# A change to a kernel

A Trainium2 kernel in raw Bass. Each change is traced through the code before it is run; then its result is given, and at the end why.

## The inputs

The reference program's inputs, by name, type and shape:

~~~text
x: float32 [8, 256, 1024]
ctx_4096: float32 [8, 256, 1024]
mask_1x1xSxS2_bk0: bool [1, 1, 256, 256]
g_xattn: float32 [1]
g_ffn: float32 [1]
L0_xattn_Wq: float32 [1024, 4096]
L0_xattn_Wk: float32 [1024, 1024]
L0_xattn_Wv: float32 [1024, 1024]
L0_xattn_Wo: float32 [4096, 1024]
L0_ffn_W_base: float32 [1024, 1024]
L0_ffn_b_base: float32 [1024]
L0_ffn_W_gate: float32 [8, 1024]
L0_ffn_W_thr: float32 [1, 1024]
L0_ffn_b_thr: float32 [1]
L0_ffn_A: float32 [8, 16, 1024]
L0_ffn_B: float32 [8, 1024, 16]
~~~

## The kernel

This version passes the check below. Parts that the changes do not touch are left out, as marked.

~~~python
import concourse.bass as bass
from concourse import mybir
from contextlib import ExitStack
F32 = mybir.dt.float32
F32R = mybir.dt.float32r
F16 = mybir.dt.float16
U8 = mybir.dt.uint8
ALU = mybir.AluOpType
ACT = mybir.ActivationFunctionType
AX = mybir.AxisListType.X
P = 128
NB, S, D = 8, 256, 1024
HQ, HK, DH = 32, 8, 128
GQ = HQ // HK
ROWS = NB * S
PAIR = 2 * S
NP = ROWS // PAIR
TP = PAIR // P
DC = D // P
# ... lines 20 to 31 left out
HS = 16.0
BS = 8.0
PAIRS_PER_HALF = 2
# ... lines 35 to 40 stand in the diff
        return
    eng.wait_ge(sem, value)
def build(nc, x, ctx, mask, g_xattn, g_ffn, wq, wk, wv, wo, w_base, b_base, w_gate, w_thr, b_thr, a_dn, b_up,
          tables, out):
    x_rows = x.rearrange("b s d -> (b s) d")
    ctx_rows = ctx.rearrange("b s d -> (b s) d")
# ... lines 47 to 49 left out
    v_scr = nc.dram_tensor("v_scr", (HK, NP, P, TP * 2 * DH), F16, kind="Internal").ap()
    xn_scr = nc.dram_tensor("xn_scr", (NP, P, 2 * DC * PAIR), F16, kind="Internal").ap()
    x1_scr = nc.dram_tensor("x1_scr", (ROWS, D), F32, kind="Internal").ap()
    with ExitStack() as whole:
        def sem(name):
            return whole.enter_context(nc.semaphore(name))
        def sb(stack, name, shape, dt):
            return stack.enter_context(nc.sbuf_tensor(name, shape, dt))
        bank = [whole.enter_context(nc.psum_tensor(f"bank{i}", [P, 512], F32)) for i in range(8)]
        tab = sb(whole, "tab", [P, 2 * S + P], F32)
        cos_k, sin_k, ident = tab[:, 0:S], tab[:, S:2 * S], tab[:, 2 * S:2 * S + P]
        cos_q = sb(whole, "cos_q", [P, S], F32)
        sin_q = sb(whole, "sin_q", [P, S], F32)
# ... lines 63 to 68 left out
        ph1 = ExitStack()
        wk_hi = sb(ph1, "wk_hi", [P, DC, D], F16)
        wk_lo = sb(ph1, "wk_lo", [P, DC, D], F16)
        ctx_raw = sb(ph1, "ctx_raw", [P, TP, D], F32)
        x_raw = sb(ph1, "x_raw", [P, TP, D], F32)
        wv_hi = sb(ph1, "wv_hi", [P, DC, D], F16)
        wv_lo = sb(ph1, "wv_lo", [P, DC, D], F16)
        ct_hi = sb(ph1, "ct_hi", [P, DC, PAIR], F16)
        ct_lo = sb(ph1, "ct_lo", [P, DC, PAIR], F16)
        xst = sb(ph1, "xst", [P, 2, DC, PAIR], F16)
        NST1 = 3
# ... lines 80 to 86 stand in the diff
        mask_u8 = sb(ph1, "mask_u8", [P, 2, S], U8)
        mask_f = sb(ph1, "mask_f", [P, 2, S], F32)
        row_any = sb(ph1, "row_any", [P, 2, 2], F32)
        row_wide = sb(ph1, "row_wide", [P, 2, P], F32)
        ones_w = sb(ph1, "ones_w", [P, P], F32)
        ph1.close()
        ph2 = ExitStack()
        xn = sb(ph2, "xn", [P, PAIRS_PER_HALF, 2, DC, PAIR], F16)
# ... lines 95 to 97 left out
        q_s = sb(ph2, "q_s", [P, 2, PAIR], F16)
        qa = sb(ph2, "qa", [P, PAIR], F32)
        qb = sb(ph2, "qb", [P, PAIR], F32)
# ... lines 101 to 111 left out
        wq_s, wo_s = (wq_even, wq_odd), (wo_even, wo_odd)
# ... lines 113 to 121 left out
        stats3 = sb(ph3, "stats3", [P, 2, 12], F32)
        mv3 = sb(ph3, "mv3", [P, 2, 16], F32)
        thr_bias = sb(ph3, "thr_bias", [P, 8], F32)
        sb(ph3, "gap_small", [P, 1600], F32)
        NX = 4
        x1t = sb(ph3, "x1t", [P, NX, D], F32)
# ... lines 128 to 135 left out
        xn2 = sb(ph3, "xn2", [P, 2, D], F32)
# ... lines 137 to 149 left out
        ctx_in = [sem(f"ctx_in{t}") for t in range(TP)]
        x_in = [sem(f"x_in{t}") for t in range(TP)]
        wst1_in = [sem(f"wst1_in{t}") for t in range(NST1)]
        wk_hi_set = sem("wk_hi_set")
        wk_lo_set = sem("wk_lo_set")
        wv_hi_set = sem("wv_hi_set")
        wv_scaled = sem("wv_scaled")
        wv_lo_set = sem("wv_lo_set")
        tr_done = sem("tr_done")
# ... lines 159 to 162 left out
        kr_a = sem("kr_a")
        kr_read = sem("kr_read")
        k_roped = sem("k_roped")
        k_hi = sem("k_hi")
        k_lo = sem("k_lo")
        v_hi = sem("v_hi")
        v_lo = sem("v_lo")
        ln1_stat = sem("ln1_stat")
        ln1_rstd = sem("ln1_rstd")
        ln1 = sem("ln1")
        mhalf_set = sem("mhalf_set")
        k_out = [sem("k_out0"), sem("k_out1")]
        v_out = sem("v_out")
        xn_out = sem("xn_out")
        wst2_in = [sem("wst2_in0"), sem("wst2_in1")]
        w_hi = sem("w_hi")
        w_lo = sem("w_lo")
        kv_in = [sem("kv_in0"), sem("kv_in1")]
        xn_in = [sem("xn_in0"), sem("xn_in1")]
        y_in = [sem("y_in0"), sem("y_in1")]
        y_out = [sem("y_out0"), sem("y_out1")]
        q_done = sem("q_done")
        q_a = sem("q_a")
        q_read = sem("q_read")
        q_roped = sem("q_roped")
        q_hi = sem("q_hi")
        q_lo = sem("q_lo")
        logits_done = sem("logits_done")
# ... lines 191 to 217 left out
        ln3_stat = sem("ln3_stat")
        ln3_rstd = sem("ln3_rstd")
        ln3 = sem("ln3")
# ... lines 221 to 233 left out
        NTR1 = 2 * DC * NP
        def transposes(more):
            order = []
# ... lines 237 to 246 stand in the diff
        def weight_banks():
            n = 0
            for f in range(2):
# ... lines 250 to 264 left out
        def _(sp):
            sp.dma_start(tab[:, :], tables).then_inc(tab_in, 16)
            for t in range(TP):
                sp.dma_start(ctx_raw[:, t, :], ctx_rows[t * P:(t + 1) * P, :]).then_inc(ctx_in[t], 16)
# ... lines 269 to 293 stand in the diff
                sp.dma_start(k_scr[g, q, :, :], kst[:, g % 2, :, :].rearrange("p a t -> p (a t)")
                             ).then_inc(k_out[g % 2], 16)
            def store_xn(q, more):
                sp.wait_ge(tr_lo, after_bank(q, more, "x", 7))
                sp.dma_start(xn_scr[q, :, :], xst[:, :, :, :].rearrange("p a c t -> p (a c t)")).then_inc(xn_out, 16)
            def store_v(q):
# ... lines 300 to 310 stand in the diff
                            sp.wait_ge(tr_done, after_bank(q, True, "x", 7))
                            sp.dma_start(x_raw[:, r, :], x_rows[bass.ds(q * PAIR + PAIR + r * P, P), :]
                                         ).then_inc(x_in[r], 16)
                    if more_ctx:
                        sp.wait_ge(tr_done, after_bank(q, True, "ctx", 2 * t + 1))
                        sp.dma_start(ctx_raw[:, t, :], ctx_rows[bass.ds(q * PAIR + 2 * PAIR + t * P, P), :]
                                     ).then_inc(ctx_in[t], 16)
                store_xn(q, True)
                store_v(q)
            pair_io(0, True)
            with sp.Fori(1, NP - 2) as q:
                pair_io(q, True)
# ... lines 323 to 328 stand in the diff
                if j < 4:
                    src = wq[2 * j * P:(2 * j + 2) * P, bass.ds(g * GQ * DH, GQ * DH)].rearrange(
                        "(c p) n -> p c n", p=P)
                    dst = wst2[:, j % 2, :].rearrange("p (c n) -> p c n", c=2)
                else:
                    src = wo[bass.ds(g * GQ * DH + (j - 4) * DH, P), :]
                    dst = wst2[:, j % 2, :]
                sp.dma_start(dst, src).then_inc(wst2_in[j % 2], 16)
# ... lines 337 to 341 left out
            def load_xn(b, half):
                sp.dma_start(xn[:, b, :, :, :].rearrange("p a c t -> p (a c t)"),
                             xn_scr[half * PAIRS_PER_HALF + b, :, :]).then_inc(xn_in[b], 16)
# ... lines 345 to 347 left out
            def load_y(b, half):
                sp.dma_start(y[:, b, :, :], y_rows(x_rows, b, half)).then_inc(y_in[b], 16)
            def store_y(b, half):
                sp.dma_start(y_rows(x1_scr, b, half), y[:, b, :, :]).then_inc(y_out[b], 16)
            sp.wait_ge(k_done, HK * NP)
# ... lines 353 to 383 stand in the diff
                    if turn and u == 5:
                        sp.wait_ge(q_done, 8 * it + 4)
                        load_xn(0, 1)
                    if isinstance(it, int) and it == HK:
                        if u == 1:
                            sp.wait_ge(q_done, 8 * it)
                            load_xn(1, 1)
                            for k in range(2):
                                sp.wait_ge(y_added[k], 8 * it - LAG)
# ... lines 393 to 396 left out
                        if u == 5:
                            for k in range(2):
                                sp.wait_ge(y_added[k], 8 * it)
# ... lines 400 to 414 left out
            def load_x1(i, slot):
                sp.dma_start(x1t[:, slot, :], x1_scr[bass.ds(i * P, P), :]).then_inc(x1_in[slot], 16)
            sp.wait_ge(w_lo, 8 * NIT)
            sp.wait_ge(q_done, NSTEP - GQ)
# ... lines 419 to 422 left out
            sp.wait_ge(q_done, NSTEP)
# ... lines 424 to 454 left out
        def _(pool):
            nc.gpsimd.memset(mhalf[:, :], -0.5).then_inc(mhalf_set, 1)
            pool.wait_ge(mhalf_set, 1)
# ... lines 458 to 477 stand in the diff
                    pool.wait_ge(exp_done, 2 * s + b + 1)
                    e_b = e_t[:, b, :, :].rearrange("p k t -> p (k t)")
                    nc.gpsimd.tensor_tensor(e_b, e_b, mask_t[:, :], ALU.mult).then_inc(masked, 1)
                    pool.wait_ge(masked, 2 * s + b + 1)
                    at_least(pool, esum_lo, s)
# ... lines 483 to 495 left out
            def biased(i, u):
                pool.wait_ge(ln3, i + 1)
                nc.gpsimd.tensor_tensor(x1t[:, u, :], x1t[:, u, :], bias_row[:, :], ALU.add).then_inc(x1_biased, 1)
# ... lines 499 to 507 left out
        def _(act):
            act.wait_ge(g_in, 32)
            nc.scalar.activation(gates[:, 2:4], gates[:, 0:2], ACT.Tanh).then_inc(tanh_g, 1)
            def bank_hi(n, par, dst):
                act.wait_ge(tr_done, n + 1)
                src = bank[par][:, :]
                if len(dst.shape) == 3:
                    src = src.rearrange("p (a b) -> p a b", a=dst.shape[1])
                nc.scalar.activation(dst, src, ACT.Copy).then_inc(tr_hi, 1)
# ... lines 517 to 530 stand in the diff
                    at_least(act, q_done, 8 * it if not isinstance(it, int) or it > 0 else 0)
                    dst = wq_s[par][:, 0, 2 * j:2 * j + 2, :].rearrange("p c n -> p (c n)")
                else:
# ... lines 534 to 547 stand in the diff
                        t, f = divmod(m, 2)
                        if kind == "ctx":
                            act.wait_ge(v_done, 2 * TP * q + 2 * (t + 1))
                            bank_hi(DC + 16 * q + k, k % 2, ct_hi[:, 4 * f:4 * f + 4, t * P:(t + 1) * P])
                        else:
                            at_least(act, xn_out, 16 * q)
                            bank_hi(DC + 16 * q + k, k % 2, xst[:, 0, m, :])
                    if v == 2 * TP:
                        continue
                    if not more:
                        split_piece(v, v, 0, 0)
                    t, f = divmod(v, 2)
                    act.wait_ge(v_done, 2 * TP * q + v + 1)
                    at_least(act, v_out, 16 * q)
                    nc.scalar.activation(vst[:, 4 * f:4 * f + 4, t, 0, :],
                                         bank[4 + v % 2][:, :].rearrange("p (g d) -> p g d", g=4),
                                         ACT.Copy, scale=VS / WS).then_inc(v_hi, 1)
            pair(0, True)
# ... lines 566 to 581 stand in the diff
            def steps(it, par, first=False, last=False):
                for u in range(SPI):
                    s = SPI * it + u
                    for b in range(2):
                        act.wait_ge(logits_done, 2 * s + b + 1)
# ... lines 587 to 593 left out
                        nc.scalar.activation(e_b, e_b, ACT.Exp, scale=MAX_ATTN).then_inc(exp_done, 1)
                    if first and u == GQ:
                        act.wait_ge(xn_out, 16 * NP)
# ... lines 597 to 603 stand in the diff
                    at_least(act, den_done, s)
                    nc.scalar.activation(esum_r[:, 0, :], esum[:, :], ACT.Copy).then_inc(esum_hi, 1)
                    if not (last and u == SPI - 1):
                        q_high(s + 1)
                    for b in range(2):
                        act.wait_ge(weighted, 2 * s + b + 1)
                        at_least(act, av_done, s)
                        nc.scalar.activation(w_s[:, 0, b, :, :], e_t[:, b, :, :], ACT.Copy).then_inc(p_hi, 1)
# ... lines 612 to 617 left out
            def bank3_hi(n, dst, src, scale=1.0):
                act.wait_ge(tr3_done, n + 1)
                nc.scalar.activation(dst, src, ACT.Copy, scale=scale).then_inc(tr3_hi, 1)
            act.wait_ge(q_done, NSTEP)
# ... lines 622 to 630 left out
            def tile(i, par, more):
# ... lines 632 to 640 left out
                nc.scalar.activation(hwt[:, 0, :], bank[7][:, 0:P], ACT.Copy).then_inc(hwt_hi, 1)
# ... lines 642 to 649 left out
        def _(dve):
# ... lines 651 to 657 left out
            def bank_lo(n, par, dst, hi):
                dve.wait_ge(tr_hi, n + 1)
                src = bank[par][:, :]
                if len(dst.shape) == 3:
                    src = src.rearrange("p (a b) -> p a b", a=dst.shape[1])
                nc.vector.tensor_tensor(dst, src, hi, ALU.subtract).then_inc(tr_lo, 1)
            for m in range(DC):
# ... lines 665 to 676 stand in the diff
                    hi, lo = (wq_s[par][:, k, 2 * j:2 * j + 2, :].rearrange("p c n -> p (c n)") for k in range(2))
                else:
                    hi, lo = (wo_s[par][:, k, j - 4, :] for k in range(2))
                nc.vector.scalar_tensor_tensor(lo, wst2[:, j % 2, :], WS, hi, ALU.mult, ALU.subtract
                                               ).then_inc(w_lo, 1)
# ... lines 682 to 688 left out
            def masks_and_gates():
# ... lines 690 to 692 left out
                link(nc.vector.tensor_tensor(cos_q[:, :], bank[7][:, 0:S], cos_k, ALU.mult))
                link(nc.vector.tensor_tensor(sin_q[:, :], bank[7][:, 0:S], sin_k, ALU.mult))
                dve.wait_ge(tanh_g, 1)
# ... lines 696 to 702 stand in the diff
                groups = st.rearrange("p (g k) -> p g k", k=3)
                dve.wait_ge(stat, 8 * n + 1)
                nc.vector.tensor_reduce(m[:, 1:2], groups[:, :, 1], AX, ALU.add).then_inc(stat, 1)
                dve.wait_ge(stat, 8 * n + 2)
                nc.vector.tensor_scalar(m[:, 0:1], m[:, 1:2], 0.25, None, ALU.mult).then_inc(stat, 1)
                dve.wait_ge(stat, 8 * n + 3)
                nc.vector.tensor_scalar(m[:, 4:8], groups[:, :, 1], m[:, 0:1], None, ALU.subtract).then_inc(stat, 1)
                dve.wait_ge(stat, 8 * n + 4)
                nc.vector.scalar_tensor_tensor(m[:, 8:12], m[:, 4:8], D / 4.0, m[:, 4:8], ALU.mult, ALU.mult
                                               ).then_inc(stat, 1)
                dve.wait_ge(stat, 8 * n + 5)
                nc.vector.tensor_tensor(m[:, 12:16], m[:, 8:12], groups[:, :, 2], ALU.add).then_inc(stat, 1)
                dve.wait_ge(stat, 8 * n + 6)
# ... lines 716 to 726 stand in the diff
                half = [P // 2, 2, S]
                lo, hi = slice(0, P // 2), slice(P // 2, P)
                nc.vector.tensor_tensor(ra[:, :].rearrange(two, b=2), src[:, :].rearrange(two, b=2),
                                        cos.unsqueeze(1).broadcast_to(wide), ALU.mult).then_inc(a_set, 1)
                nc.vector.tensor_tensor(rb[lo, :].rearrange(two, b=2), src[hi, :].rearrange(two, b=2),
                                        sin[hi, :].unsqueeze(1).broadcast_to(half), ALU.mult)
                nc.vector.tensor_tensor(rb[hi, :].rearrange(two, b=2), src[lo, :].rearrange(two, b=2),
                                        sin[lo, :].unsqueeze(1).broadcast_to(half), ALU.mult).then_inc(b_set, 1)
# ... lines 735 to 753 stand in the diff
                        t, f = divmod(m, 2)
                        cols = (slice(None), slice(4 * f, 4 * f + 4), slice(t * P, (t + 1) * P))
                        if kind == "ctx":
                            bank_lo(DC + 16 * q + k, k % 2, ct_lo[cols], ct_hi[cols])
                        else:
                            bank_lo(DC + 16 * q + k, k % 2, xst[:, 1, m, :], xst[:, 0, m, :])
                    if v == 2 * TP:
                        continue
                    if not more:
                        split_piece(v, v, 0)
                    t, f = divmod(v, 2)
                    dve.wait_ge(v_hi, 2 * TP * q + v + 1)
                    nc.vector.scalar_tensor_tensor(
                        vst[:, 4 * f:4 * f + 4, t, 1, :], bank[4 + v % 2][:, :].rearrange("p (g d) -> p g d", g=4),
                        VS / WS, vst[:, 4 * f:4 * f + 4, t, 0, :], ALU.mult, ALU.subtract).then_inc(v_lo, 1)
            pair(0, True)
            masks_and_gates()
# ... lines 771 to 783 stand in the diff
                                               o_s[:, pb, ph, 0, :], ALU.mult, ALU.subtract).then_inc(o_lo, 1)
            def add_y(s, yb, t, k, half):
                dve.wait_ge(y_done[k], s - LAG + 1)
                dve.wait_ge(y_in[yb], 16 * (1 + half))
# ... lines 788 to 795 stand in the diff
                    b_now, h = divmod(u, GQ)
                    lagged = not (first and u < GQ)
                    half = it // HK if b_now == 1 else ((it - 1) // HK if lagged else 0)
                    if not last:
                        split_piece(8 * it + 8 + u, u, 1 - par)
# ... lines 801 to 824 left out
                    for b in range(2):
                        dve.wait_ge(p_hi, 2 * s + b + 1)
                        nc.vector.tensor_tensor(w_s[:, 1, b, :, :], e_t[:, b, :, :], w_s[:, 0, b, :, :],
                                                ALU.subtract).then_inc(p_lo, 1)
# ... lines 829 to 834 left out
            steps(NIT - 1, 1, last=True)
            o_low(NSTEP - 1, PAIRS_PER_HALF - 1, GQ - 1)
# ... lines 837 to 843 stand in the diff
            banks = list(weight_banks())
            def banks_beside(k):
                for i in beside(k):
                    n, hi, lo, src, scale = banks[i]
                    bank3_lo(n, lo, hi, src, scale)
# ... lines 849 to 864 left out
            def output(i, slot, par):
# ... lines 866 to 868 left out
                for f in range(2):
                    dve.wait_ge(ffn_done, 2 * i + f + 1)
                    cols = slice(512 * f, 512 * f + 512)
                    nc.vector.scalar_tensor_tensor(out_t[:, par, cols], bank[2 * par + f][:, :], gates[:, 5:6],
                                                   x1t[:, slot, cols], ALU.mult, ALU.add).then_inc(out_set, 1)
# ... lines 874 to 927 left out
        def _(pe):
            mm = nc.tensor.matmul
            def three(dst, st_hi, st_lo, mv_hi, mv_lo, start, stop):
                mm(dst, st_hi, mv_hi, start=start, stop=False)
                mm(dst, st_hi, mv_lo, start=False, stop=False)
                return mm(dst, st_lo, mv_hi, start=False, stop=stop)
            def transpose4(done, dst, srcs):
                for k, src in enumerate(srcs):
                    i = nc.tensor.transpose(dst[:, k * P:(k + 1) * P], src, ident)
                i.then_inc(done, 1)
# ... lines 938 to 941 left out
            for m in range(DC):
                t, f = divmod(m, 2)
                pe.wait_ge(ctx_in[t], 16)
                ctx_bank(m, m % 2, t, f)
            def mask_banks():
# ... lines 947 to 950 left out
                                                mask_f[:, k, c * P:(c + 1) * P], ident)
                i.then_inc(mask_tr, 1)
# ... lines 953 to 962 stand in the diff
                    for c in range(DC):
                        w = slice(g * DH, (g + 1) * DH)
                        i = three(bank[2 + g % 2][:, :], wk_hi[:, c, w], wk_lo[:, c, w], ct_hi[:, c, :],
                                  ct_lo[:, c, :], c == 0, c == DC - 1)
# ... lines 967 to 972 stand in the diff
                        t, f = divmod(m, 2)
                        n = DC + 16 * q + k
                        if kind == "ctx":
                            pe.wait_ge(ctx_in[t], 16 * (q + 2))
                            ctx_bank(n, k % 2, t, f)
                        else:
                            pe.wait_ge(tr_lo, n - 1)
                            transpose4(tr_done, bank[k % 2], [x_raw[:, t, m * P:(m + 1) * P] for t in range(TP)])
                    if v == 2 * TP:
                        continue
                    t, f = divmod(v, 2)
                    if v < 2:
                        pe.wait_ge(wv_lo_set, 4 + 4 * v)
                    at_least(pe, v_lo, 2 * TP * q + max(v - 1, 0))
                    for c in range(DC):
                        r, w = slice(t * P, (t + 1) * P), slice(f * 512, (f + 1) * 512)
                        i = three(bank[4 + v % 2][:, :], ct_hi[:, c, r], ct_lo[:, c, r], wv_hi[:, c, w],
                                  wv_lo[:, c, w], c == 0, c == DC - 1)
                    i.then_inc(v_done, 1)
            pair(0, True)
            mask_banks()
# ... lines 994 to 1008 stand in the diff
                    pe.wait_ge(p_hi, 2 * p + b + 1)
                    pe.wait_ge(p_lo, 2 * p + b + 1)
# ... lines 1011 to 1015 left out
            def wo_part(s, ob, par, t, k):
                at_least(pe, y_added[k], s - LAG)
                rows, cols = slice(t * P, (t + 1) * P), slice(512 * k, 512 * k + 512)
                for h in range(GQ):
# ... lines 1020 to 1030 stand in the diff
            pe.wait_ge(ones_set, 1)
            def steps(it, par, first=False, last=False):
                for u in range(SPI):
                    s = SPI * it + u
# ... lines 1035 to 1037 left out
                    if h == 0:
                        pe.wait_ge(kv_in[b_now], 32 * (it + 1))
                    pe.wait_ge(q_hi, s + 1)
                    pe.wait_ge(q_lo, s + 1)
                    for b in range(2):
# ... lines 1043 to 1048 left out
                        i.then_inc(logits_done, 1)
# ... lines 1050 to 1052 left out
                    if not ends:
                        if nu == 0:
                            pe.wait_ge(w_lo, 8 * it + 8 + 4)
                        if nh == 0:
                            pe.wait_ge(xn_in[nb], 16 * (1 + ((it + 1) // HK if nu == 0 else it // HK)))
# ... lines 1058 to 1063 left out
                    if lagged:
                        if h == 0:
                            pe.wait_ge(w_lo, 8 * (it + 1) if b_now == 1 else 8 * it)
# ... lines 1067 to 1110 left out
            def xt_banks(i, par):
                pe.wait_ge(ln3, i + 1)
# ... lines 1113 to 1119 left out
            def tile(i, par, more):
# ... lines 1121 to 1128 left out
                for f in range(2):
                    at_least(pe, out_set, 2 * i - 3 + f if not (isinstance(i, int) and i < 2) else 0)
                    cols = slice(512 * f, 512 * f + 512)
# ... lines 1132 to 1139 left out
                for f in range(2):
                    cols = slice(512 * f, 512 * f + 512)
# ... lines 1142 to 1162 left out
def kernel(**inputs):
# ... lines 1164 to 1168 left out
    def give(name, a):
        arrays[name] = a
        args.append(nc.dram_tensor(name, a.shape, mybir.dt.from_np(a.dtype), kind="ExternalInput").ap())
# ... lines 1172 to 1178 left out
~~~

## The check

Each version is built for the chip and then run in the instruction-level simulator with its race detector on. The run must end, and the outputs must be finite and agree with the reference within bounds. A version can fail by a data race, a semaphore race, a deadlock, NaN or inf, wrong values, a read of memory that it has not written, or a refusal by the build. The simulator fills memory that was never written with NaN and refuses most reads of bytes that still belong to an earlier tile.

## Change 1, to the kernel above

~~~diff
--- before.py
+++ after.py
@@ -35,6 +35,7 @@
 NIT = 2 * HK
 SPI = PAIRS_PER_HALF * GQ
 NSTEP = NIT * SPI
+FIRST_Q = 2 * TP - 1
 LAG = GQ
 def at_least(eng, sem, value):
     if isinstance(value, int) and value <= 0:
@@ -80,7 +81,7 @@
         wst1 = sb(ph1, "wst1", [P, NST1, D], F32)
         kst = sb(ph1, "kst", [P, 2, 2, PAIR], F16)
         vst = sb(ph1, "vst", [P, HK, TP, 2, DH], F16)
-        ka = sb(ph1, "ka", [P, PAIR], F32)
+        ka = sb(ph1, "ka", [P, 2, PAIR], F32)
         kb = sb(ph1, "kb", [P, PAIR], F32)
         stats = sb(ph1, "stats", [P, TP, 12], F32)
         mv = sb(ph1, "mv", [P, TP, 16], F32)
@@ -237,10 +238,16 @@
             for v in range(2 * TP):
                 if more and v >= 2:
                     order.append((v, "ctx", v - 2))
-                order.append((v, "x", v))
+                order.append((v if more else v // 2, "x", v))
             if more:
                 order += [(2 * TP, "ctx", 6), (2 * TP, "ctx", 7)]
             return list(enumerate(order))
+        def first_pieces(g):
+            return [range(3, 5), range(5, 7), range(7, 9), range(9, 11), range(11, 13), range(13, 14), range(14, 15),
+                    range(15, 16)][g]
+        def norm_slots(q):
+            first = isinstance(q, int) and q == 0
+            return [(3 + t if first else 2 * t, t) for t in range(TP)]
         def after_bank(q, more, kind, which):
             return DC + 16 * q + 1 + [k for k, (_, a, b) in transposes(more) if (a, b) == (kind, which)][0]
         NTR3W = 2 * DC + DC + 2
@@ -269,25 +276,21 @@
             sp.dma_start(mask_u8[:, :, :], mask_rows).then_inc(mask_in, 16)
             sp.dma_start(gates[:, 0:1], g_xattn.partition_broadcast(P)).then_inc(g_in, 16)
             sp.dma_start(gates[:, 1:2], g_ffn.partition_broadcast(P)).then_inc(g_in, 16)
-            def load_w(n, src):
+            def load_w(n):
                 f, j = divmod(n % 8, 4)
                 if n >= NST1:
                     if n - NST1 < 8:
                         sp.wait_ge(wk_lo_set, n - NST1 + 1)
                     else:
                         sp.wait_ge(wv_lo_set, n - NST1 - 8 + 1)
-                sp.dma_start(wst1[:, n % NST1, :].rearrange("p (c n) -> p c n", c=2),
-                             src[2 * j * P:(2 * j + 2) * P, f * 512:(f + 1) * 512].rearrange(
-                                 "(c p) n -> p c n", p=P)).then_inc(wst1_in[n % NST1], 16)
+                if n < 8:
+                    src, c = wk[:, n * DH:(n + 1) * DH], DC
+                else:
+                    src, c = wv[2 * j * P:(2 * j + 2) * P, f * 512:(f + 1) * 512], 2
+                sp.dma_start(wst1[:, n % NST1, :].rearrange("p (c n) -> p c n", c=c),
+                             src.rearrange("(c p) n -> p c n", p=P)).then_inc(wst1_in[n % NST1], 16)
             for n in range(8):
-                load_w(n, wk)
-            for n in range(8, 8 + NST1):
-                load_w(n, wv)
-            for t in range(TP):
-                sp.dma_start(x_raw[:, t, :], x_rows[t * P:(t + 1) * P, :]).then_inc(x_in[t], 16)
-            for t in range(TP):
-                sp.wait_ge(tr_done, 2 * (t + 1))
-                sp.dma_start(ctx_raw[:, t, :], ctx_rows[PAIR + t * P:PAIR + (t + 1) * P, :]).then_inc(ctx_in[t], 16)
+                load_w(n)
             def store_k(q, g):
                 sp.wait_ge(k_hi, q * HK + g + 1)
                 sp.wait_ge(k_lo, q * HK + g + 1)
@@ -300,11 +303,20 @@
                 sp.wait_ge(v_lo, (q + 1) * 2 * TP)
                 sp.dma_start(v_scr[:, q, :, :].rearrange("g p n -> p g n"),
                              vst[:, :, :, :, :].rearrange("p g t a d -> p g (t a d)")).then_inc(v_out, 16)
+            def load_first(t):
+                sp.dma_start(x_raw[:, t, :], x_rows[t * P:(t + 1) * P, :]).then_inc(x_in[t], 16)
+                load_w(8 + 2 * t)
+                load_w(9 + 2 * t)
+                if t == TP - 1:
+                    sp.wait_ge(tr_done, DC)
+                    for r in range(TP):
+                        sp.dma_start(ctx_raw[:, r, :], ctx_rows[PAIR + r * P:PAIR + (r + 1) * P, :]
+                                     ).then_inc(ctx_in[r], 16)
             def pair_io(q, more_ctx):
                 for g in range(HK):
                     store_k(q, g)
-                    if isinstance(q, int) and q == 0 and 8 + NST1 + g < 16:
-                        load_w(8 + NST1 + g, wv)
+                    if isinstance(q, int) and q == 0 and g < TP:
+                        load_first(g)
                 for t in range(TP):
                     if t == TP - 1:
                         for r in range(TP):
@@ -323,6 +335,11 @@
             pair_io(NP - 2, False)
             for g in range(HK):
                 store_k(NP - 1, g)
+            sp.wait_ge(v_out, 16 * (NP - 1))
+            def store_v_tile(t):
+                sp.wait_ge(v_lo, (NP - 1) * 2 * TP + 2 * (t + 1))
+                sp.dma_start(v_scr[:, NP - 1, :, t * 2 * DH:(t + 1) * 2 * DH].rearrange("g p n -> p g n"),
+                             vst[:, :, t, :, :].rearrange("p g a d -> p g (a d)")).then_inc(v_out, 16)
             def load_piece(n_first, n, g):
                 j = n_first
                 at_least(sp, w_lo, n - 1)
@@ -353,31 +370,40 @@
             sp.wait_ge(xn_out, 32)
             for b in range(PAIRS_PER_HALF):
                 load_xn(b, 0)
-            for j in range(8):
-                load_piece(j, j, 0)
+                for j in range(2 * b, 2 * b + 2):
+                    load_piece(j, j, 0)
+            store_v_tile(0)
+            load_piece(4, 4, 0)
+            store_xn(NP - 1, False)
             sp.wait_ge(tr_done, NTR1)
             for k in range(2):
                 sp.wait_ge(k_out[k], 16 * HK * NP // 2)
-            sp.wait_ge(v_out, 16 * (NP - 1))
             load_kv(0, 0, 0)
-            store_v(NP - 1)
+            store_v_tile(1)
+            load_piece(5, 5, 0)
             load_kv(1, 0, 0)
-            store_xn(NP - 1, False)
+            load_piece(6, 6, 0)
+            store_v_tile(2)
+            for n in range(7, 9):
+                load_piece(n % 8, n, n // 8)
+            store_v_tile(3)
+            load_piece(1, 9, 1)
             sp.wait_ge(v_done, 2 * TP * NP)
             load_y(0, 0)
-            load_y(1, 0)
-            sp.wait_ge(xn_out, 16 * NP)
-            sp.wait_ge(v_out, 16 * NP)
             def loads(it, half, g, turn=False, last=False):
                 for u in range(SPI):
-                    if not last:
+                    if not last and not (isinstance(it, int) and it == 0 and u < 2):
                         load_piece(u, 8 * it + 8 + u, (g + 1) if not turn else 0)
+                    if isinstance(it, int) and it == 0 and u == 4:
+                        load_y(1, 0)
                     if u == 1 and not (isinstance(it, int) and it == 0):
                         sp.wait_ge(av_done, 8 * it)
                         load_kv(1, g, half)
                     if u == 5 and not last:
                         sp.wait_ge(av_done, 8 * it + 4)
                         if turn:
+                            sp.wait_ge(xn_out, 16 * NP)
+                            sp.wait_ge(v_out, 16 * (NP - 1 + TP))
                             load_kv(0, 0, 1)
                         else:
                             load_kv(0, g + 1, half)
@@ -458,20 +484,31 @@
             def inverse_std(stat, rstd, n, m):
                 pool.wait_ge(stat, 8 * n + 8)
                 nc.gpsimd.tensor_tensor(m[:, 3:4], m[:, 2:3], mhalf[:, :], ALU.pow).then_inc(rstd, 1)
-            for n in range(8):
-                f, j = divmod(n, 4)
-                w = wst1[:, (8 + n) % NST1, :]
+            def wv_low(n):
+                f, j = divmod(n - 8, 4)
+                w = wst1[:, n % NST1, :]
                 cols = (slice(None), slice(2 * j, 2 * j + 2), slice(f * 512, (f + 1) * 512))
-                pool.wait_ge(wv_hi_set, n + 1)
+                pool.wait_ge(wv_hi_set, n - 7)
                 nc.gpsimd.tensor_scalar(w, w, WS, 1.0, ALU.mult, ALU.mult).then_inc(wv_scaled, 1)
-                pool.wait_ge(wv_scaled, n + 1)
+                pool.wait_ge(wv_scaled, n - 7)
                 nc.gpsimd.tensor_tensor(wv_lo[cols], w.rearrange("p (c n) -> p c n", c=2), wv_hi[cols], ALU.subtract
                                         ).then_inc(wv_lo_set, 1)
-                if n % 2 == 1:
-                    inverse_std(ln1_stat, ln1_rstd, n // 2, mv[:, n // 2, :])
+            def pair(q):
+                for g in range(HK):
+                    for slot, t in norm_slots(q):
+                        if slot == g:
+                            inverse_std(ln1_stat, ln1_rstd, TP * q + t, mv[:, t, :])
+                    pool.wait_ge(k_hi, HK * q + g + 1)
+                    at_least(pool, k_out[g % 2], 16 * (4 * q + g // 2))
+                    nc.gpsimd.tensor_tensor(kst[:, g % 2, 1, :], ka[:, g % 2, :], kst[:, g % 2, 0, :], ALU.subtract
+                                            ).then_inc(k_lo, 1)
+                    if isinstance(q, int) and q == 0:
+                        for n in first_pieces(g):
+                            if n >= 8:
+                                wv_low(n)
+            pair(0)
             with pool.Fori(1, NP) as q:
-                for t in range(TP):
-                    inverse_std(ln1_stat, ln1_rstd, TP * q + t, mv[:, t, :])
+                pair(q)
             pool.wait_ge(setup_dve, 11)
             def step(s):
                 for b in range(2):
@@ -517,14 +554,17 @@
             for m in range(DC):
                 t, f = divmod(m, 2)
                 bank_hi(m, m % 2, ct_hi[:, 4 * f:4 * f + 4, t * P:(t + 1) * P])
-            def split_w1(n, dst, done):
+            def split_w1(n):
                 f, j = divmod(n % 8, 4)
                 act.wait_ge(wst1_in[n % NST1], 16 * (n // NST1 + 1))
-                nc.scalar.activation(dst[:, 2 * j:2 * j + 2, f * 512:(f + 1) * 512],
-                                     wst1[:, n % NST1, :].rearrange("p (c n) -> p c n", c=2),
+                if n < 8:
+                    dst, c, done = wk_hi[:, :, n * DH:(n + 1) * DH], DC, wk_hi_set
+                else:
+                    dst, c, done = wv_hi[:, 2 * j:2 * j + 2, f * 512:(f + 1) * 512], 2, wv_hi_set
+                nc.scalar.activation(dst, wst1[:, n % NST1, :].rearrange("p (c n) -> p c n", c=c),
                                      ACT.Copy, scale=WS).then_inc(done, 1)
-            for n in range(8):
-                split_w1(n, wk_hi, wk_hi_set)
+            for n in range(NST1):
+                split_w1(n)
             def split_piece(n, j, par, it):
                 act.wait_ge(wst2_in[j % 2], 16 * (n // 2 + 1))
                 if j < 4:
@@ -534,14 +574,21 @@
                     at_least(act, y_done[1], 8 * it if not isinstance(it, int) or it > 0 else 0)
                     dst = wo_s[par][:, 0, j - 4, :]
                 nc.scalar.activation(dst, wst2[:, j % 2, :], ACT.Copy, scale=WS).then_inc(w_hi, 1)
+            def q_high(n):
+                act.wait_ge(q_roped, n + 1)
+                at_least(act, logits_done, 2 * n)
+                nc.scalar.activation(q_s[:, 0, :], qa[:, :], ACT.Copy).then_inc(q_hi, 1)
             def pair(q, more):
                 for g in range(HK):
                     act.wait_ge(k_roped, HK * q + g + 1)
                     at_least(act, k_out[g % 2], 16 * (4 * q + g // 2))
-                    nc.scalar.activation(kst[:, g % 2, 0, :], ka[:, :], ACT.Copy).then_inc(k_hi, 1)
+                    nc.scalar.activation(kst[:, g % 2, 0, :], ka[:, g % 2, :], ACT.Copy).then_inc(k_hi, 1)
                     if isinstance(q, int) and q == 0:
-                        split_w1(8 + g, wv_hi, wv_hi_set)
+                        for n in first_pieces(g):
+                            split_w1(n)
                 for v in range(2 * TP + 1):
+                    if not more and v == FIRST_Q + 1:
+                        q_high(0)
                     for k, (slot, kind, m) in transposes(more):
                         if slot != v:
                             continue
@@ -566,16 +613,11 @@
             with act.Fori(1, NP - 1) as q:
                 pair(q, True)
             pair(NP - 1, False)
-            def q_high(n):
-                act.wait_ge(q_roped, n + 1)
-                at_least(act, logits_done, 2 * n)
-                nc.scalar.activation(q_s[:, 0, :], qa[:, :], ACT.Copy).then_inc(q_hi, 1)
             def o_high(p, pb, ph):
                 act.wait_ge(av_done, p + 1)
                 at_least(act, y_done[1], p + 1 - LAG)
                 nc.scalar.activation(o_s[:, pb, ph, 0, :], bank[5][:, :], ACT.Copy, scale=OS / (PS * VS)
                                      ).then_inc(o_hi, 1)
-            q_high(0)
             act.wait_ge(wv_lo_set, 8)
             for k in range(2):
                 act.wait_ge(k_out[k], 16 * HK * NP // 2)
@@ -597,7 +639,7 @@
                     if not last:
                         split_piece(8 * it + 8 + u, u, 1 - par, it)
                     if first and u == 1:
-                        act.wait_ge(v_out, 16 * NP)
+                        act.wait_ge(v_out, 16 * (NP - 1 + TP))
                     if not (first and u == 0):
                         o_high(s - 1, ((u - 1) % SPI) // GQ, (u - 1) % GQ)
                     act.wait_ge(esum_done, 2 * s + 2)
@@ -665,12 +707,13 @@
                 t, f = divmod(m, 2)
                 cols = (slice(None), slice(4 * f, 4 * f + 4), slice(t * P, (t + 1) * P))
                 bank_lo(m, m % 2, ct_lo[cols], ct_hi[cols])
-            for n in range(8):
-                f, j = divmod(n, 4)
+            def wk_low(n):
                 dve.wait_ge(wk_hi_set, n + 1)
-                cols = (slice(None), slice(2 * j, 2 * j + 2), slice(f * 512, (f + 1) * 512))
-                nc.vector.scalar_tensor_tensor(wk_lo[cols], wst1[:, n % NST1, :].rearrange("p (c n) -> p c n", c=2),
+                cols = (slice(None), slice(None), slice(n * DH, (n + 1) * DH))
+                nc.vector.scalar_tensor_tensor(wk_lo[cols], wst1[:, n % NST1, :].rearrange("p (c n) -> p c n", c=DC),
                                                WS, wk_hi[cols], ALU.mult, ALU.subtract).then_inc(wk_lo_set, 1)
+            for n in range(NST1):
+                wk_low(n)
             def split_piece(n, j, par):
                 dve.wait_ge(w_hi, n + 1)
                 if j < 4:
@@ -696,7 +739,7 @@
                 link(nc.vector.tensor_scalar(gates[:, 4:5], gates[:, 2:3], 1.0 / (OS * WS), None, ALU.mult))
                 link(nc.vector.tensor_scalar(gates[:, 5:6], gates[:, 3:4], 1.0 / WS, None, ALU.mult))
             dve.wait_ge(tab_in, 16)
-            def layernorm(stat, rstd, done, n, src, dst, st, m):
+            def statistics(stat, n, src, st, m):
                 for k in range(2):
                     i = nc.vector.bn_stats(st[:, 6 * k:6 * k + 6], src[:, 512 * k:512 * k + 512])
                 i.then_inc(stat, 1)
@@ -716,11 +759,16 @@
                 nc.vector.tensor_reduce(m[:, 1:2], m[:, 12:16], AX, ALU.add).then_inc(stat, 1)
                 dve.wait_ge(stat, 8 * n + 7)
                 nc.vector.tensor_scalar(m[:, 2:3], m[:, 1:2], 1.0 / D, EPS, ALU.mult, ALU.add).then_inc(stat, 1)
+            def normalise(rstd, done, n, src, dst, m):
                 dve.wait_ge(rstd, n + 1)
                 nc.vector.tensor_scalar(dst, src, m[:, 0:1], m[:, 3:4], ALU.subtract, ALU.mult).then_inc(done, 1)
-            def norm_x(q, t):
-                dve.wait_ge(x_in[t], 16 * (q + 1))
-                layernorm(ln1_stat, ln1_rstd, ln1, TP * q + t, x_raw[:, t, :], x_raw[:, t, :], stats[:, t, :], mv[:, t, :])
+            def norm_x(q, g):
+                for slot, t in norm_slots(q):
+                    if slot == g:
+                        dve.wait_ge(x_in[t], 16 * (q + 1))
+                        statistics(ln1_stat, TP * q + t, x_raw[:, t, :], stats[:, t, :], mv[:, t, :])
+                    if slot == g - 1:
+                        normalise(ln1_rstd, ln1, TP * q + t, x_raw[:, t, :], x_raw[:, t, :], mv[:, t, :])
             def rope(src, ra, rb, cos, sin, a_set, b_set, summed, n):
                 two = "p (b t) -> p b t"
                 wide = [P, 2, S]
@@ -735,19 +783,31 @@
                 dve.wait_ge(a_set, n + 1)
                 dve.wait_ge(b_set, n + 1)
                 nc.vector.tensor_tensor(ra[:, :], ra[:, :], rb[:, :], ALU.add).then_inc(summed, 1)
+            def rope_q(n, qbank):
+                dve.wait_ge(q_done, n + 1)
+                at_least(dve, q_lo, n)
+                rope(bank[qbank], qa, qb, cos_q[:, :], sin_q[:, :], q_a, q_read, q_roped, n)
+            def q_low(n):
+                dve.wait_ge(q_hi, n + 1)
+                nc.vector.tensor_tensor(q_s[:, 1, :], qa[:, :], q_s[:, 0, :], ALU.subtract).then_inc(q_lo, 1)
+            def first_q():
+                rope_q(0, 2)
+                q_low(0)
             def pair(q, more):
                 for g in range(HK):
                     n = HK * q + g
+                    norm_x(q, g)
                     dve.wait_ge(k_done, n + 1)
-                    at_least(dve, k_lo, n)
-                    rope(bank[2 + g % 2], ka, kb, cos_k, sin_k, kr_a, kr_read, k_roped, n)
-                    dve.wait_ge(k_hi, n + 1)
-                    at_least(dve, k_out[g % 2], 16 * (4 * q + g // 2))
-                    nc.vector.tensor_tensor(kst[:, g % 2, 1, :], ka[:, :], kst[:, g % 2, 0, :], ALU.subtract
-                                            ).then_inc(k_lo, 1)
-                    if g % 2 == 1:
-                        norm_x(q, g // 2)
+                    at_least(dve, k_lo, HK * q + g - 1)
+                    at_least(dve, k_roped, n)
+                    rope(bank[2 + g % 2], ka[:, g % 2, :], kb, cos_k, sin_k, kr_a, kr_read, k_roped, n)
+                    if isinstance(q, int) and q == 0:
+                        for m in first_pieces(g):
+                            if m < 8:
+                                wk_low(m)
                 for v in range(2 * TP + 1):
+                    if not more and v == FIRST_Q + 1:
+                        first_q()
                     for k, (slot, kind, m) in transposes(more):
                         if slot != v:
                             continue
@@ -771,13 +831,6 @@
             with dve.Fori(1, NP - 1) as q:
                 pair(q, True)
             pair(NP - 1, False)
-            def rope_q(n, qbank):
-                dve.wait_ge(q_done, n + 1)
-                at_least(dve, q_lo, n)
-                rope(bank[qbank], qa, qb, cos_q[:, :], sin_q[:, :], q_a, q_read, q_roped, n)
-            def q_low(n):
-                dve.wait_ge(q_hi, n + 1)
-                nc.vector.tensor_tensor(q_s[:, 1, :], qa[:, :], q_s[:, 0, :], ALU.subtract).then_inc(q_lo, 1)
             def o_low(p, pb, ph):
                 dve.wait_ge(o_hi, p + 1)
                 nc.vector.scalar_tensor_tensor(o_s[:, pb, ph, 1, :], bank[5][:, :], OS / (PS * VS),
@@ -788,8 +841,6 @@
                 y_p = y[:, yb, t, 512 * k:512 * k + 512]
                 nc.vector.scalar_tensor_tensor(y_p, bank[6 + k][:, :], gates[:, 4:5], y_p, ALU.mult, ALU.add
                                                ).then_inc(y_added[k], 1)
-            rope_q(0, 2)
-            q_low(0)
             def steps(it, par, first=False, last=False):
                 for u in range(SPI):
                     s = SPI * it + u
@@ -837,7 +888,8 @@
             def norm_tile(i, slot, par):
                 dve.wait_ge(x1_in[slot], 16 * (i // NX + 1))
                 at_least(dve, tr3_done, NTR3W + 2 * (i - 1) if not (isinstance(i, int) and i < 2) else 0)
-                layernorm(ln3_stat, ln3_rstd, ln3, i, x1t[:, slot, :], xn2[:, par, :], stats3[:, par, :], mv3[:, par, :])
+                statistics(ln3_stat, i, x1t[:, slot, :], stats3[:, par, :], mv3[:, par, :])
+                normalise(ln3_rstd, ln3, i, x1t[:, slot, :], xn2[:, par, :], mv3[:, par, :])
             def bank3_lo(n, dst, hi, src, scale=1.0):
                 dve.wait_ge(tr3_hi, n + 1)
                 nc.vector.scalar_tensor_tensor(dst, src, scale, hi, ALU.mult, ALU.subtract).then_inc(tr3_lo, 1)
@@ -953,10 +1005,25 @@
                 for k in range(2):
                     i = nc.tensor.transpose(bank[7][:, k * P:(k + 1) * P], row_wide[:, k, :], ident)
                 i.then_inc(mask_tr, 1)
+            def q_part(n, qbank, par, b, h, part):
+                if part == 0:
+                    at_least(pe, q_read, n - 1)
+                cols = slice(h * DH, (h + 1) * DH)
+                for c in range(4 * part, 4 * part + 4):
+                    i = three(bank[qbank][:, :], wq_s[par][:, 0, c, cols], wq_s[par][:, 1, c, cols],
+                              xn[:, b, 0, c, :], xn[:, b, 1, c, :], c == 0, c == DC - 1)
+                if part == 1:
+                    i.then_inc(q_done, 1)
+            def first_q():
+                pe.wait_ge(w_lo, 4)
+                pe.wait_ge(xn_in[0], 16)
+                pe.wait_ge(kr_read, HK * NP)
+                q_part(0, 2, 0, 0, 0, 0)
+                q_part(0, 2, 0, 0, 0, 1)
             def pair(q, more):
                 for g in range(HK):
-                    if g % 4 == 0:
-                        pe.wait_ge(wk_lo_set, 4 + g)
+                    if isinstance(q, int) and q == 0:
+                        pe.wait_ge(wk_lo_set, g + 1)
                     if g == 0:
                         pe.wait_ge(tr_lo, DC + 16 * q)
                     at_least(pe, kr_read, HK * q + max(g - 1, 0))
@@ -967,6 +1034,8 @@
                     i.then_inc(k_done, 1)
                 pe.wait_ge(ln1, TP * (q + 1))
                 for v in range(2 * TP + 1):
+                    if not more and v == FIRST_Q:
+                        first_q()
                     for k, (slot, kind, m) in transposes(more):
                         if slot != v:
                             continue
@@ -994,15 +1063,6 @@
             with pe.Fori(1, NP - 1) as q:
                 pair(q, True)
             pair(NP - 1, False)
-            def q_part(n, qbank, par, b, h, part):
-                if part == 0:
-                    at_least(pe, q_read, n - 1)
-                cols = slice(h * DH, (h + 1) * DH)
-                for c in range(4 * part, 4 * part + 4):
-                    i = three(bank[qbank][:, :], wq_s[par][:, 0, c, cols], wq_s[par][:, 1, c, cols],
-                              xn[:, b, 0, c, :], xn[:, b, 1, c, :], c == 0, c == DC - 1)
-                if part == 1:
-                    i.then_inc(q_done, 1)
             def av(p, pb):
                 at_least(pe, o_lo, p)
                 for b in range(2):
@@ -1020,11 +1080,6 @@
                     i = three(bank[6 + k][:, :], o_s[:, ob, h, 0, rows], o_s[:, ob, h, 1, rows],
                               wo_s[par][:, 0, h, cols], wo_s[par][:, 1, h, cols], h == 0, h == GQ - 1)
                 i.then_inc(y_done[k], 1)
-            pe.wait_ge(w_lo, 4)
-            pe.wait_ge(xn_in[0], 16)
-            pe.wait_ge(kr_read, HK * NP)
-            q_part(0, 2, 0, 0, 0, 0)
-            q_part(0, 2, 0, 0, 0, 1)
             pe.wait_ge(tr_lo, NTR1)
             pe.wait_ge(v_lo, 2 * TP * NP)
             pe.wait_ge(setup_dve, 13)
~~~

### Trace

1. Hunks, in order.
 - `FIRST_Q = 7`. `ka` gains two slots (+2 KiB).
 - `transposes(False)` packs x banks two per slot. `first_pieces` and `norm_slots` are new.
 - SP: `load_w` takes column slices of `wk`. wv and x loads move into `load_first`. The last pair's `store_v` becomes four `store_v_tile`. Pieces, kv and y are re-ordered, and the `xn_out`/`v_out` waits move to the turn.
 - Pool takes over `k_lo` and interleaves `wv_low` and `inverse_std`.
 - ACT: `split_w1` is spread over g, `q_high(0)` moves into the last pair, and the `v_out` target becomes 112.
 - DVE: `wk_low` is spread, layernorm is split into `statistics` and `normalise`, and `first_q` is added.
 - PE: waits `wk_lo_set, g + 1`, and runs `first_q` before V group 7.

2. K weight slices. `wk[:, n*DH:(n+1)*DH]` as `(c p) n -> p c n` is [128, 8, 128], the same 1024 floats as a `wst1` slot viewed with c=8. ACT writes `wk_hi[:, :, n*128:...]`, DVE the matching `wk_lo`, and PE for group g reads exactly that slice after `wk_lo_set >= g+1`. Later pairs need no wait, as g=7 of pair 0 waited for 8. Shapes and cover hold.

3. Does the `wst1` ring reuse a slot too early? Load n for n=3..10 waits `wk_lo_set >= n-2`, so piece n-3 is finished by DVE, and by ACT before it. For n=11, `wv_lo_set >= 1` means piece 8 is finished by Pool, its in-place scaling included. For n=15 the value is 5, piece 12. Each slot is free when refilled.

4. Do the interleaved pieces of pair 0 deadlock?
 - DVE does `wk_low` 0–2, then 3,4 at g=0, 5,6 at g=1, 7 at g=2. ACT at g=0 splits 3 and 4, loaded after `wk_lo_set` 1 and 2.
 - At g=1 pieces 5 and 6 need 3 and 4, already reached. Piece 7 needs 5.
 - SP then does `store_k(0)`, x0, load 8 (needs 6), load 9 (needs 7): both come from DVE at g=1. After `store_k(1)`, load 10 needs 8 (DVE g=2) and load 11 needs `wv_lo_set` 1 (Pool g=2, after ACT's split of 8).
 - After `store_k(2)`, loads 12 and 13 need 2 and 3 (Pool g=3, pieces 9,10). After `store_k(3)`, loads 14 and 15 need 4 and 5 (Pool g=4, pieces 11,12).
 - The `k_out` waits add: ACT and Pool at g=6 want `k_out[0] >= 48`, from `store_k(4)`, which follows load 15 and so Pool g=4. That is two groups back.
 - At g=5, `k_out[1] >= 32` needs `store_k(3)` behind load 13, so Pool g=3. No cycle appears.

5. x in pair 0. `norm_slots(0)` gives slots 3,4,5,6. DVE at g=3 wants x0, issued after `store_k(0)`. At g=6 it wants x3, issued after `store_k(3)` and load 13. `normalise` of t=3 is at g=7, after Pool's `inverse_std` at g=6. For later pairs the slots are 0,2,4,6, with normalises at 1,3,5,7; Pool's Fori uses the same rule, since q is not an int there. The numbers `8*n` stay in t order. Each normalise is held by `rstd >= n+1`, behind `stat` 8n+8. All four normalises fall inside g ≤ 7.

6. `ka` reuse. `rope` n writes slot g%2, last read by ACT's `k_hi` and Pool's `k_lo` of n-2. DVE waits `k_lo >= n-1`, so n-2 is done, and Pool had waited on `k_hi`. Single `kb` was read by add n-1: `at_least(dve, k_roped, n)` covers it, which matters as the Trainium skill warns that a same-engine dependency needs a semaphore. Pool's operands are SBUF only, so its lack of PSUM access does not matter. `kst` lo is written behind the same `k_out` count as hi.

7. Last pair's transposes. The order remains x0..x7, so `after_bank` and NTR1 = 8+48+8 = 64 hold. PE, ACT and DVE use the same function. At v=0 x0 and x1 use banks 0 and 1; at v=1 x2 waits `tr_lo` for x0, which DVE does at v=0. This closes.

8. SP against the last pair. Pieces 0–3 need `w_lo` up to 2. `store_v_tile(0)` needs `v_lo` 26, from v=0,1. Piece 4 is wanted by ACT at v=4. `store_xn` needs `tr_lo` 64, reached by v=3. `store_v_tile(1)` needs 28 (v=3), then piece 5 for v=5; piece 6 for v=6. `store_v_tile(2)` needs 30 (v=5), then piece 7 for v=7. Piece 8 needs `w_lo` 7, piece 9 `w_lo` 8. Then `loads(0)` skips u=0,1, which were pieces 8 and 9. The sequence 0..15 is unbroken.

9. `first_q`. PE at v=7 waits `w_lo` 4, `xn_in[0]` 16 and `kr_read` 32, all reachable; bank 2 is free. ACT and DVE do their q part at v=8, after their v=7 work, the position on their queues it had before. `range(2 * TP + 1)` reaches 8 before `continue`. PE's `q_done` needs nothing later.

10. `v_out`. SP waits 48 before any tile store, so ACT's wait for `16*q` = 48 cannot be met by tile increments. Total is 48 + 4·16 = 112 = 16·(NP-1+TP). The turn's SP wait and ACT's u=1 wait both name the full sum. The tile slice is (g, 256 columns) on both sides.

11. Early phase-2 writes. Phase 2 reuses phase 1 addresses. `wst2`, `xn` and `wo_even` writes come behind SP's `k_lo` 32 and `k_done` 32, by which `ka`, `kb`, `mv` and `stats` are dead, so the 2 KiB shift does no harm there.

12. The removed SP waits formerly also held piece 8, and through it DVE's first step and ACT's from piece 8's split on, behind `xn_out` 64 and the last `v_out`. Could a first-step write land on `xst` or `vst`? ACT still waits `v_out` 112 before its first `o_high`, and `xn_out` 64 before piece 12's split. Sizes fit: `o_s` is as large as `vst`, and `wo_odd` as `xst`. What else lies there is declared in lines 101–111, left out. The printed lines show no unguarded writer.

13. Scratch reads: `load_kv(…, 1)` and `load_xn(0, 1)` at the turn follow the moved waits in SP order; half 0 needs only pairs 0 and 1, covered by `xn_out` 32 and `v_out` 48. `load_y(1, 0)` at u=4 comes after piece 12, before its first use in iteration 1.

14. Weighing: no printed fault. The riskiest new access is Pool's read of `ka` against the next `rope`, closed by `at_least(dve, k_lo, HK * q + g - 1)`. The remaining doubt is the hidden phase-2 layout of step 12. The forecast is a pass.

Verdict before the run: it passes the check (chance of passing: 70 in 100).

### Result

The version passed the check.

## Why change 1 passed

A near version failed with a data race:

~~~text
RaceCondition: Single-core race (core 0)
WRITE(kb) without proper synchronization with prior op READ(kb) which is DVE instruction #94, but this WRITE is only synchronized with DVE instructions through #93.
Prior Instruction I-2905 : DVE TensorTensor wait:S[kr_read]>=7 out=[dt.float32@ka_set:[[1024, 128], [1, 512]]] in=[dt.float32@ka_set:[[1024, 128], [1, 512]], dt.float32@kb_set:[[512, 128], [1, 512]]] op=AluOpType.add  update:S[k_roped]++1
Current Instruction I-2911 : DVE TensorTensor out=[dt.float32@kb_set:[[512, 64], [1, 512]]] in=[dt.float32@bank3_set+32768:[[512, 64], [1, 512]], dt.float32@tab_set+41216:[[640, 64], [0, 2], [1, 256]]] op=AluOpType.mult 
~~~

From that version to this one:

~~~diff
--- before.py
+++ after.py
@@ -800,4 +800,5 @@
                     dve.wait_ge(k_done, n + 1)
                     at_least(dve, k_lo, HK * q + g - 1)
+                    at_least(dve, k_roped, n)
                     rope(bank[2 + g % 2], ka[:, g % 2, :], kb, cos_k, sin_k, kr_a, kr_read, k_roped, n)
                     if isinstance(q, int) and q == 0:
~~~

The weak place is `kb`. The change gives `ka` two slots but leaves `kb` single, and it moves the `k_hi` wait and the `k_lo` subtraction off DVE. In the kernel before the change, DVE's `dve.wait_ge(k_hi, n + 1)` stood before the next `rope`; ACT raises `k_hi` after `k_roped`, so the add reading `kb` was known finished.

Now `at_least(dve, k_lo, HK * q + g - 1)` proves only group n-2. `rope` n writes `rb` before its own `a_set` and `b_set` waits, so only `at_least(dve, k_roped, n)` covers the add of group n-1 on every trip.

The near version lacks that line. I-2905 adds from `kb` and updates `k_roped`; its `kr_read>=7` makes it group 6. I-2911 writes `kb` from bank 3, so group 7. Groups 1 to 3 were covered because `wk_low` waits `wk_hi_set`, which ACT raises after `k_hi`; groups 4 to 6 have `statistics` with `stat` waits in between. Group 7 has only `normalise`, whose `rstd` stems from before add 6.

The rule comes from the message: a DVE write after a DVE read needs proof of completion. The Trainium skill on VectorE measures same-engine read-after-write; harm from this reversed pair on the chip was not run.

The trace in hindsight. Step 6 decided it: it saw that single `kb` was read by add n-1 and quoted `at_least(dve, k_roped, n)`. Step 6 applies the skill's read-after-write warning to a write after a read. The recounts agree: `wv_lo_set` 5 for load 15, `k_out` 48 at g=6, NTR1 = 64, `v_out` 112. Step 14 named the `ka` read by Pool as riskiest, while the near run broke on `kb`. Step 6 did not say why the hazard would first show at group 7. Step 12 rested on the left-out phase 2 declarations; the simulator's pass reports no race there.

To carry over. When one of two scratch buffers is doubled and a later wait moves to another engine, check the buffer left single: the next write on the same engine needs a wait that proves the previous read finished, or an explicit drain. Other waits may cover it on some trips only, so test the trip that has none.
